# A change to a kernel

A Trainium2 kernel in Tile for eight cores. Each change is traced through the code before it is run; then its result is given, and at the end why.

## The inputs

From the reference program:

~~~python
kernel_name = 'mk_seq_preln_d1_jaxref_r8_eccf03'
~~~

The reference program's inputs, by name, type and shape, before any split over the cores:

~~~text
L0_attn_hidden_states: bfloat16 [1, 1024, 512]
L0_attn_qkv_w: bfloat16 [12288, 512]
L0_attn_out_w: bfloat16 [512, 4096]
L0_attn_gate_w: bfloat16 [4096, 512]
L0_attn_norm_w: bfloat16 [4096]
L0_ffn_W_gate: bfloat16 [512, 8]
L0_ffn_b_gate: bfloat16 [8]
L0_ffn_W_e: bfloat16 [8, 512, 512]
L0_ffn_b_e: bfloat16 [8, 512]
~~~

## The kernel

This version passes the check below.

~~~python
import numpy as np
import ml_dtypes
from concourse import mybir
import concourse.bass as bass
F32 = mybir.dt.float32
BF16 = mybir.dt.bfloat16
F16 = mybir.dt.float16
ACT = mybir.ActivationFunctionType
OP = mybir.AluOpType
ENG = mybir.EngineType
GROUPS = [list(range(8))]
AX = ("core_a", "core_b", "hbm")
H = 4
C = 128
NCH = 8
EPS = 1e-5
PF = 528
def input_shard_spec():
    return {
        "L0_attn_qkv_w": (AX, None),
        "L0_attn_out_w": (None, AX),
        "L0_attn_gate_w": (AX, None),
        "L0_attn_norm_w": (AX,),
    }
def _tables():
    heads = 32
    base = 1.0 / 2.0 ** (8.0 / heads)
    factor = 1.0 - 1 / (32 - 1 + 1e-05) + 1e-05
    slope = (base ** (np.arange(heads) + 1.0)) * factor
    i = np.arange(C)
    diff = i[None, :] - i[:, None]
    mask = np.where(diff[None] >= 0, np.exp(-slope[:, None, None] * np.maximum(diff, 0)[None]), 0.0)
    kdec = np.exp(-slope[:, None] * (C - 1 - i)[None])
    qdec = np.exp(-slope[:, None] * (i + 1)[None])
    bd = np.exp(-slope * C)
    tab = np.zeros((8, 128, H * C + 8), np.float32)
    qd = np.zeros((8, 128, H * C), np.float32)
    for r in range(8):
        hs = slice(r * H, r * H + H)
        tab[r, :, : H * C] = mask[hs].transpose(1, 0, 2).reshape(128, H * C)
        tab[r, :, H * C : H * C + H] = kdec[hs].T
        tab[r, :, H * C + H :] = bd[hs][None]
        qd[r] = qdec[hs].reshape(1, H * C)
    p = np.arange(128)
    selr = np.zeros((128, 2, 2, 16), np.float32)
    for c in range(2):
        selr[:, c, c, :] = p[:, None] % 16 == np.arange(16)[None]
    selr = selr.reshape(128, 2, 32)
    same = (p[:, None] % 32 == np.arange(32)[None]).astype(np.float32)
    cb = np.concatenate(
        [np.eye(128, dtype=np.float32), selr.reshape(128, 64), np.tile(selr, (1, 1, 4)).reshape(128, 256), same,
         np.tile(same, (1, 4)) / 512.0], 1)
    avg = (p[:, None] % 32 == p[None] % 32) / 512.0
    m8 = 0.5 * (np.arange(8)[None] % 4 == (p // 32)[:, None])
    cf = np.concatenate([avg, m8], 1).astype(np.float32)
    return tab, qd.astype(ml_dtypes.bfloat16), cb.astype(ml_dtypes.bfloat16), cf
def kernel(tc, ins, outs):
    nc = tc.nc
    x = ins["L0_attn_hidden_states"]
    qkv_w, out_w = ins["L0_attn_qkv_w"], ins["L0_attn_out_w"]
    gate_w, norm_w = ins["L0_attn_gate_w"], ins["L0_attn_norm_w"]
    w_gate, b_gate = ins["L0_ffn_W_gate"], ins["L0_ffn_b_gate"]
    w_e, b_e = ins["L0_ffn_W_e"], ins["L0_ffn_b_e"]
    out = outs[0]
    tab_np, qd_np, cb_np, cf_np = _tables()
    tab_d = nc.inline_tensor(tab_np, name="dectab")
    qd_d = nc.inline_tensor(qd_np, name="qdectab")
    cb_d = nc.inline_tensor(cb_np, name="cbtab")
    cf_d = nc.inline_tensor(cf_np, name="cftab")
    with (
        tc.sbuf_pool(name="const", bufs=1) as cp,
        tc.sbuf_pool(name="work", bufs=2) as wp,
        tc.psum_pool(name="pp", bufs=2) as pp,
        tc.psum_pool(name="pa", bufs=1) as pa,
    ):
        cb = cp.tile([128, 608], BF16, name="cb")
        ident = cb[:, 0:128]
        selr = cb[:, 128:192].rearrange("p (c m) -> p c m", c=2)
        selr4 = cb[:, 192:448].rearrange("p (c m) -> p c m", c=2)
        same = cb[:, 448:480]
        avgb = cb[:, 480:608]
        cf = cp.tile([128, 136], F32, name="cf")
        avg, m8 = cf[:, 0:128], cf[:, 128:136]
        id16 = cp.tile([128, 128], F16, name="id16")
        xr = x[0].rearrange("(q c p) d -> q p c d", p=128, c=2)
        xt = [cp.tile([128, 2, 512], BF16, name=f"xt{q}") for q in range(4)]
        wqT = cp.tile([128, 4, 1536], BF16, name="wqT")
        wgT = cp.tile([128, 4, 512], BF16, name="wgT")
        own = cp.tile([128, H, 512], BF16, name="own")
        nc.sync.dma_start(out=xt[0][:, 0, :], in_=xr[0][:, 0, :])
        nc.scalar.dma_start(out=xt[0][:, 1, :], in_=xr[0][:, 1, :])
        nc.sync.dma_start(out=cb[:, 0:128], in_=cb_d[:, 0:128])
        pid_pool = nc.gpsimd.partition_id()
        for lo, hi in ((0, 768), (768, 1152), (1152, 1536)):
            nc.sync.dma_start_transpose(out=wqT[:, :, lo:hi], in_=qkv_w[lo:hi, :])
        tab = cp.tile([128, H * C + 8], F32, name="tab")
        nc.sync.dma_start(out=xt[1][:], in_=xr[1])
        nc.sync.dma_start_transpose(out=wgT[:], in_=gate_w[:, :])
        nc.sync.dma_start_transpose(out=own[:], in_=out_w[:, :])
        nw = cp.tile([128, H], BF16, name="nw")
        pid = nc.sync.partition_id()
        qdt = cp.tile([128, H * C], BF16, name="qdt")
        nc.sync.dma_start(out=qdt[:], in_=qd_d[bass.ds(pid, 1), :, :].rearrange("r p f -> (r p) f"))
        nc.sync.dma_start(out=xt[2][:], in_=xr[2])
        nc.sync.dma_start(out=cf[:], in_=cf_d[:, :])
        nc.sync.dma_start(out=cb[:, 128:608], in_=cb_d[:, 128:608])
        we = [cp.tile([128, 4, 512], BF16, name=f"we{e}") for e in range(8)]
        def load_we(lo, hi):
            for e in range(lo, hi):
                nc.sync.dma_start(out=we[e][:], in_=w_e[e].rearrange("(k p) h -> p k h", p=128))
        load_we(0, 5)
        xown = cp.tile([128, 4, 128], BF16, name="xown")
        xo = x[0].rearrange("(q c s t) (j f) -> s c j t q f", q=4, c=2, s=8, t=16, j=4)
        for j in range(4):
            for c in range(2):
                nc.sync.dma_start(
                    out=xown[j * 32 + c * 16 : j * 32 + c * 16 + 16, :, :],
                    in_=xo[bass.ds(pid, 1), c, j, :, :, :].rearrange("s t q f -> (s t) q f"),
                )
        wg = cp.tile([128, 4, 8], BF16, name="wg")
        bg = cp.tile([128, 8], BF16, name="bg")
        be = cp.tile([128, 2, 512], BF16, name="be")
        def load_late():
            nc.vector.memset(wg[:, 0, 0:1], 0.0)
            with nc.allow_non_contiguous_dma(reason="router weights"):
                nc.sync.dma_start(out=wg[:], in_=w_gate[:, :].rearrange("(k p) e -> p k e", p=128))
            nc.sync.dma_start(out=bg[:], in_=b_gate[:].partition_broadcast(128))
            for i in range(4):
                nc.sync.dma_start(out=be[32 * i : 32 * i + 32, :, :],
                                  in_=b_e[:, :].rearrange("(g i) h -> i g h", i=4)[i].partition_broadcast(32))
            nc.sync.dma_start(out=xt[3][:], in_=xr[3])
            load_we(5, 8)
        ones = cp.tile([128, 512], BF16, name="ones")
        nc.vector.memset(ones[:], 1.0)
        mhalf = cp.tile([128, 1], F32, name="mhalf")
        nc.vector.memset(mhalf[:], -0.5)
        nbe = cp.tile([128, 2, 512], BF16, name="nbe")
        sx = cp.tile([128, 4], F32, name="sx")
        mx = cp.tile([128, 4], F32, name="mx")
        warm = cp.tile([128, 8], F32, name="warm")
        nc.scalar.activation(warm[:], ones[:, 0:8], ACT.Silu)
        nc.scalar.copy(id16[:], ident)
        def wT(t, k, h):
            o = h * 128 if t == 3 else (3 * h + t) * 128
            return (wgT if t == 3 else wqT)[:, k, o : o + 128]
        owT = cp.tile([128, H, 512], F16, name="owT")
        xnT = [cp.tile([128, 4, 256], F16, name=f"xnT{q}") for q in range(4)]
        qT, kT, gt, vv = {}, {}, {}, {}
        part2 = [cp.tile([128, 2, PF], BF16, name=f"part{q}") for q in range(3)]
        recv2 = [cp.tile([128, 2, PF], BF16, name=f"recv{q}") for q in range(3)]
        part1 = [cp.tile([128, 512], BF16, name=f"part3{c}") for c in range(2)]
        recv1 = [cp.tile([128, 512], BF16, name=f"recv3{c}") for c in range(2)]
        pst = cp.tile([128, 2, 16], BF16, name="pst")
        rst = cp.tile([128, 2, 16], BF16, name="rst")
        nc.gpsimd.memset(pst[:], 0.0)
        part = [[t[:, c, :] for c in range(2)] for t in part2] + [[t[:] for t in part1]]
        recv = [[t[:, c, :] for c in range(2)] for t in recv2] + [[t[:] for t in recv1]]
        pstat = [[t[:, c, 512:516] for c in range(2)] for t in part2] + [[pst[:, c, 0:4] for c in range(2)]]
        rstat = [[t[:, c, 512:516] for c in range(2)] for t in recv2] + [[rst[:, c, 0:4] for c in range(2)]]
        os32 = cp.tile([128, H], F32, name="os32")
        osum = cp.tile([128, H], F16, name="osum")
        gath = [cp.tile([32, 8, 512], BF16, name=f"gath{q}") for q in range(4)]
        for q in range(4):
            if q < 3:
                nc.gpsimd.memset(part2[q][:, :, 512:PF], 0.0)
        nws = cp.tile([128, H], F32, name="nws")
        flip = [0]
        def evac(dst, src):
            flip[0] ^= 1
            if flip[0]:
                nc.vector.tensor_copy(dst, src)
            else:
                nc.scalar.copy(dst, src)
        def pow_rsqrt(dst):
            nc.gpsimd.tensor_tensor(dst, dst, mhalf[:], OP.pow)
        lnt = {}
        def keep_warm(n, tag="po"):
            ps = pa.tile([128, 512], F32, name=tag)
            for _ in range(n):
                nc.tensor.matmul(ps[:], lhsT=ones[:, 0:128], rhs=ones[:], start=True, stop=True)
        def ln_a(q, c):
            st = wp.tile([128, 6], F32, name="st")
            mv = wp.tile([128, 2], F32, name=f"mv{c}")
            rs = wp.tile([128, 1], F32, name=f"rs{c}")
            nc.vector.bn_stats(st[:], xt[q][:, c, :])
            nc.vector.bn_aggr(mv[:], st[:])
            nc.vector.tensor_scalar(rs[:], mv[:, 1:2], EPS, None, OP.add)
            pow_rsqrt(rs[:])
            lnt[q, c] = mv, rs
        def ln_b(q, c):
            mv, rs = lnt[q, c]
            xn = wp.tile([128, 512], F16, name=f"xn{c}")
            nc.vector.tensor_scalar(xn[:], xt[q][:, c, :], mv[:, 0:1], rs[:], OP.subtract, OP.mult)
            lnt[q, c] = xn
        def tr_x(q, c, pool=pp, tag="proj"):
            ps = pool.tile([128, 4, 128], F16, name=tag)
            for k in range(4):
                nc.tensor.transpose(ps[:, k, :], lnt[q, c][:, k * 128 : (k + 1) * 128], id16[:])
            (nc.scalar.copy if q == 1 and c == 1 else nc.vector.tensor_copy)(xnT[q][:, :, c * 128 : (c + 1) * 128], ps[:])
        def tr_o(i, act):
            if act:
                nc.scalar.activation(owT[:, i, :], own[:, i, :], ACT.Copy, scale=nws[:, i : i + 1],
                                     accum_out=os32[:, i : i + 1])
            else:
                nc.vector.scalar_tensor_tensor(owT[:, i, :], own[:, i, :], nws[:, i : i + 1], ones[:], OP.mult, OP.mult,
                                               accum_out=os32[:, i : i + 1])
        def proj_t(q, t, i):
            ps = pp.tile([128, 2, 256], F32, name="proj")
            for h in range(2):
                for k in range(4):
                    nc.tensor.matmul(
                        ps[:, h, :], lhsT=wT(t, k, 2 * i + h),
                        rhs=xnT[q][:, k, :], start=(k == 0), stop=(k == 3))
            if t == 3:
                if i == 0:
                    gt[q] = wp.tile([128, H, 256], F32, name="gt")
                nc.scalar.activation(gt[q][:, 2 * i : 2 * i + 2, :], ps[:], ACT.Tanh, scale=0.5)
            else:
                d = (qT, kT)[t]
                if i == 0:
                    d[q] = wp.tile([128, H, 256], BF16, name=f"qk{t}")
                nc.scalar.activation(d[q][:, 2 * i : 2 * i + 2, :], ps[:], ACT.Silu)
        def proj_v(q, c):
            ps = pp.tile([128, 512], F32, name="proj")
            for k in range(4):
                nc.tensor.matmul(ps[:], lhsT=xnT[q][:, k, c * 128 : (c + 1) * 128],
                                 rhs=wqT[:, k, :].rearrange("p (h t d) -> p t h d", h=H, t=3)[:, 2], start=(k == 0), stop=(k == 3))
            vv[q, c] = wp.tile([128, 512], BF16, name=f"vv{c}")
            nc.scalar.activation(vv[q, c][:], ps[:], ACT.Silu)
        kvs = {}
        T = {}
        mask = tab[:, 0 : H * C]
        def s1q(c):
            q, o = c // 2, (c % 2) * 128
            qd = T["qd", c] = wp.tile([128, H, 128], BF16, name="qd")
            nc.gpsimd.tensor_tensor(qd[:], qT[q][:, :, o : o + 128], qdt[:].rearrange("p (h i) -> p h i", h=H), OP.mult)
        def s1(c):
            q, o = c // 2, (c % 2) * 128
            sc = pa.tile([128, H, 128], F32, name="sc")
            for h in range(H):
                nc.tensor.matmul(sc[:, h, :], lhsT=kT[q][:, h, o : o + 128], rhs=qT[q][:, h, o : o + 128],
                                 start=True, stop=True)
            scT = wp.tile([128, H, 128], BF16, name="scT")
            nc.vector.tensor_tensor(scT[:].rearrange("p h i -> p (h i)"), sc[:].rearrange("p h i -> p (h i)"), mask, OP.mult)
            T["sc", c] = scT
            if c > 0:
                if c != 1:
                    s1q(c)
            if c < NCH - 1:
                kt = pa.tile([128, H, 128], BF16, name="kt")
                for h in range(H):
                    nc.tensor.transpose(kt[:, h, :], kT[q][:, h, o : o + 128], ident)
                kd = wp.tile([128, H, 128], BF16, name="kd")
                for h in range(H):
                    nc.scalar.mul(kd[:, h, :], kt[:, h, :], tab[:, H * C + h : H * C + h + 1])
                T["kd", c] = kd
        def s2(c):
            if c == NCH - 1:
                return
            v, kd = vv[c // 2, c % 2], T["kd", c]
            pk = pa.tile([128, H, 128], F32, name="pk")
            for h in range(H):
                nc.tensor.matmul(pk[:, h, :], lhsT=kd[:, h, :], rhs=v[:, h * 128 : (h + 1) * 128], start=True, stop=True)
            new = wp.tile([128, H, 128], BF16, name="kv", bufs=3)
            if c == 0:
                nc.vector.tensor_copy(new[:], pk[:])
            else:
                nc.vector.tensor_tensor(new[:], pk[:], T["od", c][:], OP.add)
            kvs[c + 1] = new
            if c + 1 < NCH - 1:
                od = wp.tile([128, H, 128], F32, name="od")
                nc.gpsimd.tensor_tensor(
                    od[:], new[:], tab[:, H * C + H : H * C + 2 * H].unsqueeze(2).to_broadcast([128, H, 128]), OP.mult)
                T["od", c + 1] = od
        def s3(c):
            q, o = c // 2, (c % 2) * 128
            v, scT, old = vv[q, c % 2], T["sc", c], kvs.get(c)
            n = 2 if c == NCH - 1 else H
            ats = [pa.tile([128, n, 128], F32, name=t) for t in ("at", "sc")[: H // n]]
            for h in range(H):
                at = ats[h // n][:, h % n, :]
                nc.tensor.matmul(at, lhsT=v[:, h * 128 : (h + 1) * 128], rhs=scT[:, h, :],
                                 start=True, stop=(old is None))
                if old is not None:
                    nc.tensor.matmul(at, lhsT=old[:, h, :], rhs=T["qd", c][:, h, :], start=False, stop=True)
            g = wp.tile([128, H, 128], BF16, name="g")
            sq = wp.tile([128, H, 128], BF16, name="sq")
            def gate(i):
                hs = slice(i * n, i * n + n)
                nc.vector.scalar_tensor_tensor(g[:, hs, :], gt[q][:, hs, o : o + 128], 1.0, ats[i][:], OP.add, OP.mult)
            def square(i):
                nc.scalar.activation(sq[:, i * n : i * n + n, :], ats[i][:], ACT.Square)
            if len(ats) == 1:
                gate(0)
                square(0)
            else:
                gate(0)
                square(1)
                gate(1)
                square(0)
            T["g", c], T["sq", c] = g, sq
        def s4s(c):
            g, sq, p = T["g", c], T["sq", c], pstat[c // 2][c % 2]
            ss = pa.tile([128, 2], F32, name="sm")
            for h in range(H):
                nc.tensor.matmul(ss[:, 0:1], lhsT=sq[:, h, :], rhs=ones[:, 0:1], start=(h == 0), stop=(h == H - 1))
            for h in range(H):
                nc.tensor.matmul(ss[:, 1:2], lhsT=g[:, h, :], rhs=osum[:, h : h + 1], start=(h == 0), stop=(h == H - 1))
            nc.vector.tensor_copy(p[:, 0:2], ss[:])
            nc.vector.tensor_tensor(p[:, 2:4], ss[:], p[:, 0:2], OP.subtract)
        def s4(c):
            q = c // 2
            g, p = T["g", c], part[q][c % 2]
            halves = (("po", 0, 512),) if c < NCH - 1 else (("po", 0, 256), ("pk", 256, 256))
            for tag, o, n in halves:
                po = pa.tile([128, 512], F32, name=tag)
                for h in range(H):
                    nc.tensor.matmul(po[:, 0:n], lhsT=g[:, h, :], rhs=owT[:, h, o : o + n], start=(h == 0), stop=(h == H - 1))
                if o == 0:
                    nc.scalar.copy(p[:, 0:n], po[:, 0:n])
                else:
                    nc.vector.tensor_copy(p[:, o : o + n], po[:, 0:n])
        def send(q, c=None):
            if c == 2:
                dst, src, sem, pat = rst, pst, cc.sems[9], "R (S t) c f -> S (R t) c f"
            elif c is None:
                dst, src, sem, pat = recv2[q], part2[q], cc.sems[q], "R (S t) c f -> S (R t) c f"
            else:
                dst, src, sem, pat = recv1[c], part1[c], cc.sems[3 + 5 * c], "R (S t) f -> S (R t) f"
            inc = cc.remote_dma_broadcast_einops(dst[:], src[:], remote_sem=sem, rearrange=pat, sizes={"t": 16})
            cc.wait_inc(sem, inc, acquire=[dst[:]])
        def m1s(q):
            if ("m1p", q) not in T:
                T["m1p", q] = pa.tile([128, 132], F32, name="sm")
            st = T["m1p", q][:, 128:130]
            for c in range(2):
                for i in range(2):
                    nc.tensor.matmul(st, lhsT=selr4[:, c, :], rhs=rstat[q][c][:, 2 * i : 2 * i + 2],
                                     start=(c + i == 0), stop=(c + i == 2))
            sv = wp.tile([128, 1], F32, name="sv")
            nc.vector.tensor_scalar(sv[:], st[:, 0:1], 4096.0 * EPS, None, OP.add)
            pow_rsqrt(sv[:])
            T["sv", q] = sv
        def m1t(q):
            mn = wp.tile([128, 1], F32, name="mn")
            nc.vector.scalar_tensor_tensor(mn[:], T["m1p", q][:, 129:130], T["sv", q][:], mx[:, q : q + 1], OP.mult, OP.add)
            xm = T["xm", q] = wp.tile([128, 128], F32, name="xm")
            nc.vector.tensor_scalar(xm[:], xown[:, q, :], mn[:], None, OP.subtract)
        def m1a(q, tag=None):
            r = recv[q]
            if tag is None:
                T["m1p", q] = pa.tile([128, 132], F32, name="sm")
            o2 = T["o2", q] = pa.tile([128, 128], F32, name=tag)[:] if tag else T["m1p", q][:, 0:128]
            for c in range(2):
                for j in range(4):
                    nc.tensor.matmul(o2[32 * j : 32 * j + 32, :], lhsT=selr[:, c, :], rhs=r[c][:, j * 128 : (j + 1) * 128],
                                     start=(c == 0), stop=(c == 1), tile_position=(0, 32 * j))
        def m1b(q):
            o2, sv = T["o2", q], T["sv", q]
            yc = T["yn", q] = wp.tile([128, 128], F16, name="yc")
            nc.vector.scalar_tensor_tensor(yc[:], o2, sv[:], T["xm", q][:], OP.mult, OP.add)
            y2 = wp.tile([128, 128], BF16, name="y2")
            vs = T["vs", q] = wp.tile([128, 1], BF16, name="vs")
            with nc.allow_low_precision(reason="operand of a bf16 matmul"):
                nc.scalar.activation(y2[:], yc[:], ACT.Square, accum_out=vs[:])
        def m1y(q):
            y = T["y", q] = wp.tile([128, 128], F32, name="y", bufs=3)
            nc.vector.scalar_tensor_tensor(y[:], T["o2", q], T["sv", q][:], xown[:, q, :], OP.mult, OP.add)
        def m2(q):
            vp = pa.tile([128, 1], F32, name="sm")
            nc.tensor.matmul(vp[:], lhsT=avgb, rhs=T["vs", q][:], start=True, stop=True)
            vr = wp.tile([128, 1], F32, name="vr", bufs=3)
            nc.vector.tensor_scalar(vr[:], vp[:], EPS, None, OP.add)
            pow_rsqrt(vr[:])
            T["vr", q] = vr
        def m3(q):
            pt = pa.tile([128, 128], F16, name="kt")
            nc.tensor.transpose(pt[:], T["yn", q][:], id16[:])
            ynT = wp.tile([128, 4, 32], F16, name="ynT")
            nc.vector.tensor_copy(ynT[:].rearrange("p j t -> p (j t)"), pt[:])
            T["ynT", q] = ynT
        def m4(q, g, ks=(0, 1, 2, 3), tags=None):
            ynT = T["ynT", q]
            if ks[0] == 0:
                if tags is None:
                    T["z", q, g] = [pp.tile([128, 512], F32, name="proj")[:]]
                else:
                    T["z", q, g] = [pa.tile([128, 512], F32, name=t)[:, 0 : 512 // len(tags)] for t in tags]
            zs = T["z", q, g]
            n = 512 // len(zs)
            for j, z in enumerate(zs):
                for k in ks:
                    for i in range(4):
                        nc.tensor.matmul(z[32 * i : 32 * i + 32, :], lhsT=ynT[:, k, :],
                                         rhs=we[4 * g + i][:, k, j * n : (j + 1) * n],
                                         start=(k == 0), stop=(k == 3), tile_position=(0, 32 * i))
        def m4s(q, g=0):
            z = T["z", q, g][0]
            n = z.shape[-1]
            zr = T["zr", q, g] = wp.tile([128, 512], BF16, name="zr")
            nc.scalar.mul(zr[:, 0:n], z, T["vr", q][:])
        def m4r(q, g):
            r = wp.tile([128, 512], BF16, name=f"r{g}")
            if g == 0 and ("zr", q, g) not in T:
                m4s(q)
            zs = T["z", q, g]
            n = 512 // len(zs)
            for j, z in enumerate(zs):
                js = slice(j * n, j * n + n)
                if j == 0 and ("zr", q, g) in T:
                    nc.vector.tensor_tensor(r[:, js], T["zr", q, g][:, js], nbe[:, g, js], OP.max)
                else:
                    nc.vector.scalar_tensor_tensor(r[:, js], z, T["vr", q][:], nbe[:, g, js], OP.mult, OP.max)
            T["r", q, g] = r
        def m5(q, tag="sm", mid=None):
            lg = pa.tile([128, 8], F32, name=tag)
            ynT = T["ynT", q]
            for k in range(4):
                for i in range(4):
                    nc.tensor.matmul(lg[32 * i : 32 * i + 32, :], lhsT=ynT[:, k, :], rhs=wg[:, k, :],
                                     start=(k == 0), stop=(k == 3), tile_position=(0, 32 * i))
            ls = wp.tile([128, 8], F32, name="ls")
            nc.vector.scalar_tensor_tensor(ls[:], lg[:], T["vr", q][:], bg[:], OP.mult, OP.add)
            lg = ls
            top = wp.tile([128, 8], F32, name="top")
            nc.vector.max(top[:], lg[:])
            ew = wp.tile([128, 8], F32, name="ew")
            nc.vector.scalar_tensor_tensor(ew[:], lg[:], top[:, 1:2], m8, OP.is_ge, OP.mult)
            if mid:
                mid()
            w2 = wp.tile([128, 2], F32, name="w2")
            nc.vector.reduce_sum(w2[:], ew[:].rearrange("p (g e) -> p g e", g=2), axis=mybir.AxisListType.X)
            T["w2", q] = w2
        def m5w(q):
            w2 = T["w2", q]
            selw = wp.tile([128, 2, 32], BF16, name="selw")
            for g in range(2):
                nc.scalar.mul(selw[:, g, :], same, w2[:, g : g + 1])
            T["selw", q] = selw
        def m6(q):
            selw = T["selw", q]
            mo = pa.tile([128, 128], F32, name="po")
            for n, (g, t) in enumerate(((0, be[:, 0, :]), (1, be[:, 1, :]), (0, T["r", q, 0][:]), (1, T["r", q, 1][:]))):
                for j in range(4):
                    nc.tensor.matmul(mo[32 * j : 32 * j + 32, :], lhsT=selw[:, g, :], rhs=t[:, j * 128 : (j + 1) * 128],
                                     start=(n == 0), stop=(n == 3), tile_position=(0, 32 * j))
            yo = wp.tile([128, 128], BF16, name="yo")
            nc.vector.tensor_tensor(yo[:], mo[:], T["y", q][:], OP.add)
            inc = cc.remote_dma_broadcast_einops(
                gath[q][:], yo[:], remote_sem=cc.sems[4 + q], repeat="R (j p) f -> S p R (j f)", sizes={"p": 32})
            cc.wait_inc(cc.sems[4 + q], inc, acquire=[gath[q][:]])
            o_r = out[0].rearrange("(q c r t) d -> q c t r d", q=4, c=2, r=8)
            for c in range(2):
                (nc.sync, nc.scalar if q == 3 else nc.sync)[c].dma_start(out=o_r[q, c], in_=gath[q][c * 16 : (c + 1) * 16, :, :])
        def m4f(q):
            for g in range(2):
                m4(q, g)
                m4r(q, g)
        with tc.manual_schedule(engines={ENG.PE, ENG.Activation, ENG.DVE, ENG.Pool}):
            keep_warm(10)
            ln_a(0, 0)
            ln_a(0, 1)
            ln_b(0, 0)
            ln_b(0, 1)
            nc.gpsimd.tensor_copy(tab[:, 0:8], lnt[0, 0][:, 0:8])
            nc.gpsimd.dma_start(out=tab[:], in_=tab_d[bass.ds(pid_pool, 1), :, :].rearrange("r p f -> (r p) f"))
            with nc.allow_non_contiguous_dma(reason="512 norm weights"):
                nc.gpsimd.dma_start(out=nw[:], in_=norm_w[:].rearrange("(h d) -> d h", d=128))
            tr_x(0, 0, pa, "kt")
            tr_x(0, 1, pa, "at")
            ps = pp.tile([128, 2, 256], F32, name="proj")
            for c in range(2):
                cs = slice(c * 128, c * 128 + 128)
                for h in range(2):
                    for k in range(4):
                        nc.tensor.matmul(ps[:, h, cs], lhsT=wT(1, k, h), rhs=xnT[0][:, k, cs], start=(k == 0), stop=(k == 3))
            kT[0] = wp.tile([128, H, 256], BF16, name="qk1")
            nc.scalar.activation(kT[0][:, 0:2, :], ps[:], ACT.Silu)
            proj_t(0, 0, 0)
            kq = [pp.tile([128, 2, 256], F32, name="proj") for _ in range(2)]
            for h in range(2):
                for t in (1, 0):
                    for k in range(4):
                        nc.tensor.matmul(kq[t][:, h, :], lhsT=wT(t, k, 2 + h), rhs=xnT[0][:, k, :], start=(k == 0), stop=(k == 3))
            nc.scalar.activation(kT[0][:, 2:4, :], kq[1][:], ACT.Silu)
            nc.scalar.activation(qT[0][:, 2:4, :], kq[0][:], ACT.Silu)
            proj_v(0, 0)
            ln_a(1, 0)
            ln_a(1, 1)
            s1(0)
            proj_v(0, 1)
            ln_b(1, 0)
            ln_b(1, 1)
            s2(0)
            s1(1)
            tr_x(1, 0, pa, "po")
            tr_x(1, 1, pa, "at")
            s1q(1)
            proj_t(0, 3, 0)
            nc.vector.tensor_scalar(nws[:], nw[:], 0.5 * 64.0, None, OP.mult)
            tr_o(2, False)
            proj_t(0, 3, 1)
            s2(1)
            tr_o(3, False)
            tr_o(0, True)
            tr_o(1, True)
            nc.vector.tensor_scalar(osum[:], os32[:], 1.0 / 512.0, None, OP.mult)
            s3(0)
            proj_t(1, 1, 0)
            s4(0)
            s4s(0)
            s3(1)
            proj_t(1, 1, 1)
            s4(1)
            s4s(1)
            load_late()
            with tc.collective(replica_groups=GROUPS, shared_outs=[t[:] for t in recv2 + recv1 + [rst] + gath], sems=10) as cc:
                send(0)
                ln_a(2, 0)
                ln_a(2, 1)
                proj_t(1, 0, 0)
                proj_t(1, 0, 1)
                proj_v(1, 0)
                for q in range(1, 4):
                    a, b, n, p = 2 * q, 2 * q + 1, q + 1, q - 1
                    s1(a)
                    if q < 3:
                        proj_v(q, 1)
                    else:
                        proj_t(q, 3, 0)
                    if q > 1:
                        m5(q - 2)
                        m5w(q - 2)
                    s2(a)
                    s1(b)
                    if q == 1:
                        nc.vector.reduce_sum(sx[:], xown[:], axis=mybir.AxisListType.X)
                        xp = pa.tile([128, 4], F32, name="sm")
                        nc.tensor.matmul(xp[:], lhsT=avg, rhs=sx[:], start=True, stop=True)
                        nc.vector.tensor_copy(mx[:], xp[:])
                    if q < 3:
                        ln_b(n, 0)
                        ln_b(n, 1)
                        proj_t(q, 3, 0)
                    if q == 2:
                        m6(0)
                    m1a(p)
                    m1s(p)
                    proj_t(q, 3, 1)
                    if q < 3:
                        tr_x(n, 0, pa, "kt")
                        tr_x(n, 1, pa, "po")
                    s2(b)
                    s3(a)
                    if q < 3:
                        proj_t(n, 1, 0)
                    else:
                        proj_v(q, 1)
                    if q > 0:
                        m1t(p)
                        m1b(p)
                        m1y(p)
                    s4(a)
                    s4s(a)
                    if q == 3:
                        send(3, 0)
                    s3(b)
                    if q > 0:
                        m2(p)
                        m3(p)
                    if q < 3:
                        proj_t(n, 1, 1)
                    else:
                        m4(1, 0, (0, 1))
                    if q < 3:
                        s4(b)
                        s4s(b)
                        send(q)
                    else:
                        s4s(b)
                        send(3, 2)
                        s4(b)
                        send(3, 1)
                    if q == 1:
                        nc.gpsimd.tensor_scalar(nbe[:], be[:], -1.0, None, OP.mult)
                    if q == 1:
                        ln_a(3, 0)
                        ln_a(3, 1)
                    if q < 3:
                        proj_t(n, 0, 0)
                        proj_t(n, 0, 1)
                        if q == 1:
                            m4f(0)
                        proj_v(n, 0)
                m4(1, 0, (2, 3))
                m4s(1)
                m5(2, "sc")
                m4(1, 1, (0, 1))
                m1s(3)
                m4(1, 1, (2, 3))
                m4s(1, 1)
                m5w(2)
                m4r(1, 0)
                m1t(3)
                m4(2, 0, (0, 1), tags=("pk",))
                m4r(1, 1)
                m1a(3, "at")
                m1b(3)
                m4(2, 0, (2, 3))
                m3(3)
                m4s(2)
                m4(2, 1, (0, 1))
                m2(3)
                m4(2, 1, (2, 3))
                m4s(2, 1)
                m6(1)
                m4r(2, 0)
                m5(3)
                m4(3, 0)
                m4r(2, 1)
                m5w(3)
                m4s(3)
                m4(3, 1, tags=("sc", "pk"))
                m6(2)
                m1y(3)
                m4s(3, 1)
                m4r(3, 0)
                m4r(3, 1)
                m6(3)
~~~

## The check

Each version is built for the chip and then run in the instruction-level simulator with its race detector on. The run must end, and the outputs must be finite and agree with the reference within bounds. A version can fail by a data race, a semaphore race, a deadlock, NaN or inf, wrong values, a read of memory that it has not written, or a refusal by the build. The simulator fills memory that was never written with NaN and refuses most reads of bytes that still belong to an earlier tile. Tile gives a tile its slot at its first write; tiles of one tag take their slots in the order in which the code first writes them, while other ready work may be reordered; a deadlock over slots is found when the kernel is built.

## Change 1, to the kernel above

~~~diff
--- before.py
+++ after.py
@@ -477,7 +477,7 @@
             kT[0] = wp.tile([128, H, 256], BF16, name="qk1")
             nc.scalar.activation(kT[0][:, 0:2, :], ps[:], ACT.Silu)
             proj_t(0, 0, 0)
-            kq = [pp.tile([128, 2, 256], F32, name="proj") for _ in range(2)]
+            kq = [pa.tile([128, 2, 256], F32, name=t) for t in ("pk", "sc")]
             for h in range(2):
                 for t in (1, 0):
                     for k in range(4):
@@ -485,6 +485,7 @@
             nc.scalar.activation(kT[0][:, 2:4, :], kq[1][:], ACT.Silu)
             nc.scalar.activation(qT[0][:, 2:4, :], kq[0][:], ACT.Silu)
             proj_v(0, 0)
+            nc.vector.tensor_scalar(nws[:], nw[:], 0.5 * 64.0, None, OP.mult)
             ln_a(1, 0)
             ln_a(1, 1)
             s1(0)
@@ -496,16 +497,15 @@
             tr_x(1, 0, pa, "po")
             tr_x(1, 1, pa, "at")
             s1q(1)
+            tr_o(0, True)
+            tr_o(2, False)
+            tr_o(3, False)
             proj_t(0, 3, 0)
-            nc.vector.tensor_scalar(nws[:], nw[:], 0.5 * 64.0, None, OP.mult)
-            tr_o(2, False)
             proj_t(0, 3, 1)
             s2(1)
-            tr_o(3, False)
-            tr_o(0, True)
             tr_o(1, True)
+            s3(0)
             nc.vector.tensor_scalar(osum[:], os32[:], 1.0 / 512.0, None, OP.mult)
-            s3(0)
             proj_t(1, 1, 0)
             s4(0)
             s4s(0)
@@ -533,15 +533,15 @@
                         m5w(q - 2)
                     s2(a)
                     s1(b)
+                    if q < 3:
+                        ln_b(n, 0)
+                        ln_b(n, 1)
+                        proj_t(q, 3, 0)
                     if q == 1:
                         nc.vector.reduce_sum(sx[:], xown[:], axis=mybir.AxisListType.X)
                         xp = pa.tile([128, 4], F32, name="sm")
                         nc.tensor.matmul(xp[:], lhsT=avg, rhs=sx[:], start=True, stop=True)
                         nc.vector.tensor_copy(mx[:], xp[:])
-                    if q < 3:
-                        ln_b(n, 0)
-                        ln_b(n, 1)
-                        proj_t(q, 3, 0)
                     if q == 2:
                         m6(0)
                     m1a(p)
~~~

### Trace

1. Hunks in diff order.
 - Hunk 1: `kq` moves from two `proj` slots of `pp` to the `pa` tags `pk` (index 0) and `sc` (index 1). Shape stays [128, 2, 256] F32, 2 KiB per partition.
 - Hunk 2: the DVE write of `nws` moves up, to just after `proj_v(0, 0)`.
 - Hunk 3: `tr_o(0, True)`, `tr_o(2, False)` and `tr_o(3, False)` move ahead of `proj_t(0, 3, 0)`. `tr_o(1, True)` stays after `s2(1)`. The `osum` write moves below `s3(0)`. Buffers: `owT`, `os32`, `osum`.
 - Hunk 4: in the q loop, `ln_b(n, ·)` and `proj_t(q, 3, 0)` move ahead of the q == 1 block that makes `sx`, `xp` (tag `sm`) and `mx`.

2. PSUM space. `pp` holds `proj` with two buffers, so 2 banks. `pa` holds `po`, `sc`, `kt`, `pk`, `at` and `sm`, one each, so 6 banks. Total 8 before and after. No tag is new, and 2·256·4 = 2048 bytes is one bank, equal to `pk[:, h, :]` with H·128 F32. Space closes.

3. Order over the `sc` and `pk` slots. The loop runs `for t in (1, 0)`, so PE first writes `kq[1]` (`sc`), then `kq[0]` (`pk`). These are different tags, so their relative order does not matter. Does a later tile of either tag wait on something behind it? The next `sc` is in `s1(0)`, and needs `nc.scalar.activation(kT[0][:, 2:4, :], kq[1][:], ACT.Silu)`. The next `pk` is in `s2(0)`, and needs the Silu of `kq[0]`. Both Silus come before `proj_v(0, 0)` on ACT and depend only on PE work already issued. No cycle.

4. Accumulation bits. In bank `sc`, h = 0 runs k = 0..3 and ends; later h = 1 starts with `start=(k == 0)` in the same bank. The Trainium skill's PSUM page says such a start clears the bits of the whole bank but not the data. The h = 0 group is already complete, so its values stay. Bank `pk` follows the same pattern for t = 0. The two groups interleave across banks, never inside one. The index mapping is unchanged: `kq[1]` goes to `kT`, `kq[0]` to `qT`, columns 2:4.

5. The `proj` ring now sees `ps` (k), `proj_t(0, 0, 0)`, then `proj_v(0, 0)`. That last one reuses the slot of `ps`, which was read by the Silu into `kT[0][:, 0:2, :]`, earlier on ACT. `ps` is not read later. Closed.

6. `nws` early. It reads `nw`, filled by a Pool-queue DMA that appears after `ln_b(0, 1)` in the code. Could DVE then wait for Pool while Pool waits for DVE? Pool's work up to that DMA is the two `pow_rsqrt` calls, the `tensor_copy` from `lnt[0, 0]` and the `tab` DMA; their DVE inputs come from `ln_a(0, ·)` and `ln_b(0, ·)`, all ahead of `nws`. The pows of `ln_a(1, ·)` lie behind the DMA. No cycle, and the bytes are written before being read.

7. `tr_o` moves. Readers of `nws` still come after its write. `own` comes from `nc.sync.dma_start_transpose(out=own[:], in_=out_w[:, :])`, issued before any sync item that depends on compute. `ones` is memset early. ACT runs `tr_o(0)` after the `xnT[1]` copy; DVE runs 2 and 3. PE work of `proj_t(0, 3, 0)` needs none of these results, and its tanh merely queues behind `tr_o(0)`. Operands and engines are those of the earlier calls. A delay, no loop.

8. `osum` after `s3(0)`. It reads `os32[:]`, columns 0 and 1 from ACT, 2 and 3 from DVE. All four `tr_o` calls precede it in the code, the last being `tr_o(1, True)`, ahead of `square(0)` on ACT. The first reader of `osum` is `s4s(0)`, after `s4(0)`. Does `s3` read `osum`? `s3(0)` reads `v`, `scT`, `gt` and the `at` tile only. `s4(0)` needs all of `owT`, complete by then. ACT's `tr_o(1)` does not wait for `osum`, so DVE's wait ends.

9. `s3(0)` itself still follows both gate projections. Its `at` slot was last `tr_x(1, 1, pa, "at")`, drained by the `nc.scalar.copy` branch. Gate and square read that bank from two engines; Tile's bank tracker serializes that pair.

10. Loop hunk. For q = 1, n = 2: `ln_b(2, c)` reads `lnt[2, c]` made by `ln_a(2, c)` right after `send(0)`. `xn{c}` has two buffers; the x-tile 0 contents were consumed by `tr_x(0, ·)` and the `tab` copy. `proj_t(1, 3, 0)` needs `xnT[1]`, ready, and its `proj` slots are drained by earlier ACT work. Next, `xp` takes `sm`, last used by `s4s(1)` and read by DVE; `m1a(0)` takes it after `mx` is copied. `mx` is first read in `m1t(0)`, later. For q = 2 the q == 1 block is skipped and `ln_b(3, ·)`, `proj_t(2, 3, 0)` still precede `m6(0)`, so nothing changes. For q = 3 neither branch runs. `send` and its semaphores are untouched.

11. Weighing. No step left a fault. The riskiest new access is PE's write of `kq` into the `sc` and `pk` banks that `s1(0)` and `s2(0)` reuse; the two Silu lines ahead of `proj_v(0, 0)` release them in time. The forecast is that the version passes, with only timing altered.

Verdict before the run: it passes the check (chance of passing: 95 in 100).

### Result

The version passed the check.

## Why change 1 passed

A near version deadlocked:

~~~text
concourse.bass_interp.DeadlockException: Deadlock detected!
Tile sm_641 (needed by I-642, InstMatmult from kernel.py::547) is waiting for a slot of tag 'sm' (without tag= or offset=, a tile's tag is its name) of pool 'pa' (bufs=1); all of that tag's slots are held by sm_624.
If the tiles on a line above must be live at the same time, raise bufs= for their tag or give some of them another tag.
Core 0, ins I-643, InstTensorCopy from kernel.py::548 deadlocked waiting for instruction I-642, InstMatmult from kernel.py::547 to complete in instruction I-643
[cut]
~~~

From that version to this one:

~~~diff
--- before.py
+++ after.py
@@ -538,8 +538,4 @@
                         ln_b(n, 1)
                         proj_t(q, 3, 0)
-                    if q == 2:
-                        m6(0)
-                    m1a(p)
-                    m1s(p)
                     if q == 1:
                         nc.vector.reduce_sum(sx[:], xown[:], axis=mybir.AxisListType.X)
@@ -547,4 +543,8 @@
                         nc.tensor.matmul(xp[:], lhsT=avg, rhs=sx[:], start=True, stop=True)
                         nc.vector.tensor_copy(mx[:], xp[:])
+                    if q == 2:
+                        m6(0)
+                    m1a(p)
+                    m1s(p)
                     proj_t(q, 3, 1)
                     if q < 3:
~~~

A place where the order can break is the single `sm` slot in the q == 1 trip. `m1a(0)` takes it as `T["m1p", q]`, and that tile stays in use well after `m1s(0)`: `m1t(0)` reads column 129, and `m1b(0)` and `m1y(0)` read columns 0 to 127, all after `s3(a)`. Change 1 moves `ln_b` and `proj_t(q, 3, 0)` ahead of `xp`, but `xp` is still written and copied by `nc.vector.tensor_copy(mx[:], xp[:])` before `m1a(p)`. That copy is the last read of `xp`, so the slot is free when `m1a(0)` writes.

The near version puts `m1a(p)` and `m1s(p)` before the `xp` block. Its message has sm_641, needed by the matmul I-642, waiting for the slot held by sm_624, while the copy I-643 waits for I-642. From the code, sm_641 is `xp` and sm_624 is the `m1p` tile, the last `sm` tile written before `xp` in the near version. Its remaining DVE readers stand behind I-643 in the manual order, and `m1t(0)` also reads `mx`. The wait therefore closes on itself.

The rule comes from the message and the code: with `bufs=1`, a tile's last reader must not wait, through its data or its engine's order, on the write of the tag's next tile. Only the build and the simulator are shown; no run of the passing version on a chip is shown.

The trace in hindsight. The forecast was right. Step 10 decided it: "`m1a(0)` takes it after `mx` is copied" is the order whose reversal deadlocks in the near version. It did not say that `m1p` is held until `m1y(0)`, and step 11 ranked the `kq` banks as riskier.

Step 6 is false in "Pool's work up to that DMA is the two `pow_rsqrt` calls, the `tensor_copy` from `lnt[0, 0]` and the `tab` DMA": four earlier `nc.gpsimd.memset` calls are left out, one on `pst` and three on `part2`, and so is `nc.gpsimd.partition_id()`. The same step's "their DVE inputs come from `ln_a(0, ·)` and `ln_b(0, ·)`" leaves out `mhalf`, which `pow_rsqrt` reads and `nc.vector.memset(mhalf[:], -0.5)` writes. The Pool memsets read no DVE result, and that DVE memset is also ahead of `nws`, so the conclusion stands. Step 2 writes `pk[:, h, :]` where it means the whole `pk` tile: that slice is 128 F32, or 512 bytes, and only the whole tile is 2048 bytes.

The pass settles for this build and simulator run the doubts over the `sc` and `pk` slots and the early `nws` write.

To carry over. When work is reordered around a single-buffer PSUM tag in a manual schedule, follow each tile to its last reader, not just its first copy. Here a short-lived tile such as `xp`, whose copy `mx` a reader of `m1p` also needs, must be written and drained before the long-lived `m1p` takes the same slot.
